# A change to a kernel

A Trainium2 kernel in Tile for eight cores. Each change is traced through the code before it is run; then its result is given, and at the end why.

## The inputs

From the reference program:

~~~python
kernel_name = 'mk_seq_preln_d1_jaxref_r4_86093f'
~~~

The reference program's inputs, by name, type and shape, before any split over the cores:

~~~text
L0_attn_hidden_states: bfloat16 [2, 2048, 256]
L0_attn_Wq: bfloat16 [256, 256]
L0_attn_bq: bfloat16 [256]
L0_attn_Wk: bfloat16 [256, 256]
L0_attn_bk: bfloat16 [256]
L0_attn_Wv: bfloat16 [256, 256]
L0_attn_bv: bfloat16 [256]
L0_attn_Ws: bfloat16 [256, 256]
L0_attn_bs: bfloat16 [256]
L0_ffn_Wg: bfloat16 [256, 8]
L0_ffn_bg: bfloat16 [8]
L0_ffn_W1: bfloat16 [8, 256, 1024]
L0_ffn_b1: bfloat16 [8, 1024]
L0_ffn_W2: bfloat16 [8, 1024, 256]
L0_ffn_b2: bfloat16 [8, 256]
~~~

## The kernel

This version passes the check below.

~~~python
import numpy as np
import concourse.bass as bass
from concourse import mybir
from concourse.masks import make_identity
from concourse.kernels.custom_comms.mesh import tile_mesh_allgather_device
BF = mybir.dt.bfloat16
F32 = mybir.dt.float32
I32 = mybir.dt.int32
AF = mybir.ActivationFunctionType
ALU = mybir.AluOpType
AX = mybir.AxisListType
ET = mybir.EngineType
EPS = 1e-5
NE = 8
def input_shard_spec():
    return {"L0_attn_hidden_states": (None, ("core_a", "core_b", "hbm"), None)}
def kernel(tc, ins, outs):
    nc = tc.nc
    x = ins["L0_attn_hidden_states"]
    out = outs[0]
    V, S, T, G, SY = nc.vector, nc.scalar, nc.tensor, nc.gpsimd, nc.sync
    from contextlib import ExitStack
    es = ExitStack()
    const = es.enter_context(tc.sbuf_pool(name="const", bufs=1))
    work = es.enter_context(tc.sbuf_pool(name="work", bufs=2))
    ppool = es.enter_context(tc.sbuf_pool(name="probs", bufs=4))
    psC = es.enter_context(tc.psum_pool(name="psC", bufs=1))
    psM = es.enter_context(tc.psum_pool(name="psM", bufs=2))
    psS = es.enter_context(tc.psum_pool(name="psS", bufs=2))
    def misc(shape, dt=F32):
        return psM.tile(shape, dt, tag="m", name="m")
    def score_tile(shape=(128, 2, 512), dt=F32):
        return psS.tile(list(shape), dt, tag="sc", name="sc")
    es.enter_context(tc.manual_schedule(engines={ET.PE, ET.Activation, ET.SP}))
    def after(inst, other, cls=mybir.DependencyClass.NoSync):
        tc.add_manual_dep(
            inst.ins, other.ins.name,
            mybir.DependencyInfo(cls, mybir.DependencyReason.DATA),
            reason="keeps the first exchange ahead")
    wraw = {}
    xt = [const.tile([128, 2, 256], BF, name=f"xt{b}") for b in range(2)]
    def load_x(b):
        SY.dma_start(out=xt[b][:], in_=x[b].rearrange("(p j) d -> p j d", j=2))
    def load_w(n, eng):
        t = const.tile([128, 2, 256], BF, name="raw" + n)
        eng.dma_start(out=t[:], in_=ins["L0_attn_" + n].rearrange("(a p) e -> p a e", p=128))
        wraw[n] = t
    load_x(0)
    load_w("Wk", S)
    ident = const.tile([128, 128], BF, name="ident")
    identf = const.tile([128, 128], F32, name="identf")
    make_identity(nc, ident[:])
    KA = [[const.tile([128, 8, 256], BF, name=f"KA{b}{r}") for r in range(2)] for b in range(2)]
    VA = [[const.tile([128, 8, 2, 8, 18], BF, name=f"VA{b}{r}") for r in range(2)] for b in range(2)]
    flat = lambda t: t[:].rearrange("p r f -> p r f") if len(t.shape) == 3 else t[:].rearrange("p r j h d -> p r (j h d)")
    cm = tc.collective(replica_groups=[list(range(8))], shared_outs=[flat(t) for b in range(2) for t in KA[b] + VA[b]], sems=8)
    cc = cm.__enter__()
    vraw = const.tile([8, 128], BF, name="vraw")
    V.memset(vraw[:], 0.0)
    for i, n in enumerate(("L0_attn_bk", "L0_attn_bq", "L0_attn_bs")):
        G.dma_start(out=vraw[2 * i : 2 * i + 2, :], in_=ins[n].rearrange("(a p) -> a p", p=128))
    load_w("Wv", SY)
    load_w("Wq", S)
    load_w("Ws", SY)
    load_x(1)
    hm = np.zeros((128, 12), np.float32)
    for p in range(128):
        hm[p, (p // 16) % 4] = 1.0
    hm[:, 4:12] = np.arange(8)
    hmask = const.tile([128, 12], F32, name="hmask")
    SY.dma_start(out=hmask[:], in_=nc.inline_tensor(hm, name="hm")[:])
    vl = [const.tile([128, 2, 2, 8, 18], BF, name=f"vl{b}") for b in range(2)]
    kl = [const.tile([128, 2, 256], BF, name=f"kl{b}") for b in range(2)]
    for b in range(2):
        V.memset(vl[b][:, :, :, :, 16:18], 1.0)
    w1 = [const.tile([128, 2, 1024], BF, name=f"w1_{e}") for e in range(NE)]
    w2 = [const.tile([128, 8, 256], BF, name=f"w2_{e}") for e in range(NE)]
    vecs = const.tile([128, 128], BF, name="vecs")
    bv_bc = const.tile([128, 256], BF, name="bv_bc")
    bg_bc = const.tile([128, NE], BF, name="bg_bc")
    wg_bf = const.tile([128, 2, NE], BF, name="wg_bf")
    b2 = const.tile([NE, 256], BF, name="b2")
    xr = const.tile([128, 4, 256], F32, name="xr")
    wg = const.tile([128, 2, NE], F32, name="wg")
    def late_loads():
        SY.dma_start(out=vecs[0:64, :], in_=ins["L0_ffn_b1"].rearrange("e (c p) -> (e c) p", p=128))
        SY.dma_start(out=bv_bc[:], in_=ins["L0_attn_bv"][:].partition_broadcast(128))
        SY.dma_start(out=bg_bc[:], in_=ins["L0_ffn_bg"][:].partition_broadcast(128))
        SY.dma_start(out=wg_bf[:], in_=ins["L0_ffn_Wg"].rearrange("(a p) e -> p a e", p=128))
        SY.dma_start(out=b2[:], in_=ins["L0_ffn_b2"][:, :])
        for c in range(4):
            G.tensor_tensor(xr[:, c, :], xt[c // 2][:, c % 2, :], bv_bc[:], ALU.add)
        G.tensor_copy(wg[:], wg_bf[:])
    def weight_loads(behind):
        for e in range(NE):
            i = SY.dma_start(out=w1[e][:], in_=ins["L0_ffn_W1"][e].rearrange("(a p) f -> p a f", p=128))
            if e == 0:
                after(i, behind, mybir.DependencyClass.Sync)
        for e in range(NE):
            SY.dma_start(out=w2[e][:], in_=ins["L0_ffn_W2"][e].rearrange("(c p) d -> p c d", p=128))
    warm = const.tile([128, 1], F32, name="warm")
    epst = const.tile([128, 1], F32, name="epst")
    V.memset(warm[:], 1.0)
    V.memset(epst[:], EPS)
    S.activation(warm[:], warm[:], AF.Sqrt)
    def rstd_of(mv, n, tag):
        ve = work.tile([128, n], F32, tag=tag + "ve", name="ve")
        V.tensor_scalar(ve[:], mv[:, :, 1], EPS, None, ALU.add)
        sh = work.tile([128, n], I32, tag=tag + "sh", name="sh")
        V.tensor_scalar(sh[:], ve[:].bitcast(I32), 1, None, ALU.logical_shift_right)
        yi = work.tile([128, n], I32, tag=tag + "yi", name="yi")
        V.tensor_scalar(yi[:], sh[:], -1.0, float(0x5F3759DF), ALU.mult, ALU.add)
        y = yi[:].bitcast(F32)
        for it in range(2):
            t = work.tile([128, n], F32, tag=tag + "t", name="t")
            V.tensor_tensor(t[:], ve[:], y, ALU.mult)
            V.scalar_tensor_tensor(t[:], t[:], -0.5, y, ALU.mult, ALU.mult)
            y2 = work.tile([128, n], F32, tag=tag + f"y{it}", name="y2")
            V.scalar_tensor_tensor(y2[:], t[:], 1.5, y, ALU.add, ALU.mult)
            y = y2[:]
        return y
    xnT = [const.tile([128, 2, 256], BF, name=f"xnT{b}") for b in range(2)]
    def ln(b):
        st = work.tile([128, 2, 6], F32, tag="st", name="st")
        mv = work.tile([128, 2, 2], F32, tag="mv", name="mv")
        for j in range(2):
            V.bn_stats(st[:, j, :], xt[b][:, j, :])
        for j in range(2):
            V.bn_aggr(mv[:, j, :], st[:, j, :])
        sd = work.tile([128, 2], F32, tag="sd", name="sd")
        S.activation(sd[:], mv[:, :, 1], AF.Sqrt, bias=epst[:])
        rs = work.tile([128, 2], F32, tag="rs", name="rs")
        V.reciprocal(rs[:], sd[:])
        xn = work.tile([128, 2, 256], BF, tag="xn", name="xn")
        for j in range(2):
            V.tensor_scalar(xn[:, j, :], xt[b][:, j, :], mv[:, j, 0:1], rs[:, j : j + 1], ALU.subtract, ALU.mult)
        return xn
    def prep_tr(b, xn):
        ps = misc([128, 2, 256], BF)
        for j in range(2):
            for eb in range(2):
                T.transpose(ps[:, eb, j * 128 : (j + 1) * 128], xn[:, j, eb * 128 : (eb + 1) * 128], ident[:])
        V.tensor_copy(xnT[b][:], ps[:])
    def prep_k(b):
        ps = misc([128, 2, 256])
        for rt in range(2):
            for eb in range(2):
                T.matmul(ps[:, rt, :], wT["Wk"][:, eb, rt * 128 : (rt + 1) * 128], xnT[b][:, eb, :], start=eb == 0, stop=eb == 1)
        S.activation(kl[b][:, 0, :], ps[:, 0, :], AF.Identity, bias=bk[:, 0:1])
        V.tensor_scalar(kl[b][:, 1, :], ps[:, 1, :], bk[:, 1:2], None, ALU.add)
    def prep_v(b):
        ps = misc([128, 2, 256])
        for j in range(2):
            for eb in range(2):
                T.matmul(ps[:, j, :], xnT[b][:, eb, j * 128 : (j + 1) * 128], wT["Wv"][:, eb, :], start=eb == 0, stop=eb == 1)
        for rt in range(2):
            V.tensor_copy(vl[b][:, rt, :, :, 0:16], ps[:, :, rt * 128 : (rt + 1) * 128].rearrange("p j (h d) -> p j h d", d=16))
    def exchange(i, dst, src):
        inc = cc.remote_dma_broadcast_einops(flat(dst), src, remote_sem=cc.sems[i], repeat="R p f -> S p R f")
        cc.wait_inc(cc.sems[i], inc, acquire=[flat(dst)])
    def send_k(b, r):
        exchange(4 * b + r, KA[b][r], kl[b][:, r, :])
    def send_v(b, r):
        exchange(4 * b + 2 + r, VA[b][r], vl[b][:, r].rearrange("p j h d -> p (j h d)"))
    qx, qps, qth = {}, {}, {}
    def prep_q_mm(c):
        ps = misc([128, 4, 128])
        for k, n in enumerate(("Wq", "Ws")):
            for rt in range(2):
                for eb in range(2):
                    T.matmul(ps[:, 2 * k + rt, :], wT[n][:, eb, rt * 128 : (rt + 1) * 128], xnT[c // 2][:, eb, (c % 2) * 128 : (c % 2 + 1) * 128], start=eb == 0, stop=eb == 1)
        qps[c] = ps
    def prep_q_act(c):
        ps = qps[c]
        th = work.tile([128, 2, 128], F32, tag="th", name="th", bufs=1)
        for rt in range(2):
            S.activation(th[:, rt, :], ps[:, 2 + rt, :], AF.Tanh, bias=hbs[:, rt : rt + 1], scale=0.5)
        q1 = work.tile([128, 2, 128], BF, tag="q1", name="q1")
        qm = work.tile([128, 2, 4, 128], BF, tag="qm", name="qm", bufs=1)
        t = work.tile([128, 2, 4, 128], BF, tag="qx", name="qx", bufs=4)
        s1 = work.tile([128, 2, 128], BF, tag="s1", name="s1")
        for rt in range(2):
            V.tensor_scalar(q1[:, rt, :], ps[:, rt, :], bq[:, rt : rt + 1], None, ALU.add)
        for j in range(4):
            V.tensor_scalar(qm[:, :, j, :], q1[:], hmask[:, j : j + 1], None, ALU.mult)
        for rt in range(2):
            V.tensor_scalar(s1[:, rt, :], th[:, rt, :], 0.05, 1.0, ALU.mult, ALU.add)
            last = V.tensor_tensor(t[:, rt], qm[:, rt], s1[:, rt : rt + 1, :].to_broadcast([128, 4, 128]), ALU.mult)
        qx[c] = t
        return last
    slots = [(c, g, j, rt) for c in range(4) for rt in range(2) for g in range(8) for j in range(2)]
    sc_tiles, p_tiles, accs = {}, {}, {}
    def emit_scores(k):
        c, g, j, rt = slots[k]
        ps = score_tile()
        for rg in range(2):
            sl = slice(64 * rg, 64 * rg + 64)
            T.matmul(ps[:, rg, :], KA[c // 2][rt][sl, g, j * 128 : (j + 1) * 128], qx[c][sl, rt, :, :], start=True, stop=True)
        sc_tiles[k] = ps
    def emit_exp(k):
        p = ppool.tile([128, 2, 512], BF, tag="p", name="p")
        S.activation(p[:], sc_tiles.pop(k)[:], AF.Exp, scale=0.25)
        p_tiles[k] = p
    def emit_ctx(k):
        c, g, j, rt = slots[k]
        if k % 32 == 0:
            accs[c] = [psC.tile([128, 16, 17], F32, tag=f"acc{h}", name=f"acc{h}") for h in range(2)]
        p = p_tiles.pop(k)
        for rg in range(2):
            for jj in range(4):
                h = rt * 8 + rg * 4 + jj
                for hf in range(2):
                    sl = slice(64 * hf, 64 * hf + 64)
                    last = T.matmul(
                        accs[c][hf][:, h, :],
                        p[sl, rg, jj * 128 : (jj + 1) * 128],
                        VA[c // 2][rt][sl, g, j, h - 8 * rt, 0:17],
                        start=(k % 32 == 0 and rg == 0 and jj == 0),
                        stop=(k % 32 == 31 and rg == 1 and jj == 3),
                        skip_group_check=True,
                    )
        return last
    x2, x2n, xm, xf, wt, acc, hpre, lg = {}, {}, {}, {}, {}, {}, {}, {}
    def post_norm(c):
        a0, a1 = accs.pop(c)
        cs = work.tile([128, 16, 17], F32, tag="cs", name="cs", bufs=1)
        V.tensor_copy(cs[:], a0[:])
        V.tensor_tensor(cs[:], cs[:], a1[:], ALU.add)
        rc = work.tile([128, 16], F32, tag="rc", name="rc")
        V.reciprocal(rc[:], cs[:, :, 16])
        t = work.tile([128, 16, 16], F32, tag="x2", name="x2")
        V.tensor_tensor(t[:], cs[:, :, 0:16], rc[:].unsqueeze(2).to_broadcast([128, 16, 16]), ALU.mult)
        tf = t[:].rearrange("p h d -> p (h d)")
        V.tensor_tensor(tf, tf, xr[:, c, :], ALU.add)
        x2[c] = tf
        st = work.tile([128, 6], F32, tag="st2", name="st2")
        V.bn_stats(st[:], tf)
        mv = work.tile([128, 1, 2], F32, tag="mv2", name="mv2")
        V.bn_aggr(mv[:, 0, :], st[:])
        rs = rstd_of(mv[:], 1, "m")
        n = work.tile([128, 256], F32, tag="x2n", name="x2n", bufs=1)
        V.tensor_scalar(n[:], tf, mv[:, 0, 0:1], rs[:, 0:1], ALU.subtract, ALU.mult)
        x2n[c] = n
    def post_tr(c):
        ps = misc([128, 2, 128])
        for eb in range(2):
            T.transpose(ps[:, eb, :], x2n[c][:, eb * 128 : (eb + 1) * 128], identf[:])
        f = work.tile([128, 2, 128], F32, tag="xf", name="xf")
        V.tensor_copy(f[:], ps[:])
        b = work.tile([128, 2, 128], BF, tag="xm", name="xm")
        V.tensor_copy(b[:], f[:])
        xf[c], xm[c] = f, b
    def gate_mm(c):
        ps = misc([128, NE])
        for eb in range(2):
            T.matmul(ps[:], xf[c][:, eb, :], wg[:, eb, :], start=eb == 0, stop=eb == 1)
        l = work.tile([128, NE], F32, tag="l", name="l")
        V.tensor_tensor(l[:], ps[:], bg_bc[:], ALU.add)
        m8 = work.tile([128, 8], F32, tag="m8", name="m8")
        V.max(m8[:], l[:])
        nmd = work.tile([128, 1], F32, tag="nmd", name="nmd")
        V.tensor_scalar(nmd[:], m8[:, 0:1], m8[:, 1:2], -0.5, ALU.add, ALU.mult)
        ix = work.tile([128, 8], mybir.dt.uint32, tag="ix", name="ix")
        V.max_index(ix[:], m8[:], l[:])
        fx = work.tile([128, 2], F32, tag="fx", name="fx")
        V.tensor_copy(fx[:], ix[:, 0:2])
        mk = work.tile([128, NE], F32, tag="mk", name="mk")
        V.tensor_scalar(mk[:], hmask[:, 4:12], fx[:, 0:1], 0.5, ALU.is_equal, ALU.mult)
        mk2 = work.tile([128, NE], F32, tag="mk2", name="mk2")
        V.tensor_scalar(mk2[:], hmask[:, 4:12], fx[:, 1:2], 0.5, ALU.is_equal, ALU.mult)
        V.tensor_tensor(mk[:], mk[:], mk2[:], ALU.add)
        lg[c] = (l, nmd, mk)
    def gate_act(c):
        l, nmd, mk = lg[c]
        ex = work.tile([128, NE], F32, tag="ex", name="ex")
        S.activation(ex[:], l[:], AF.Tanh, bias=nmd[:])
        w = const.tile([128, NE], F32, name=f"w{c}")
        V.scalar_tensor_tensor(w[:], ex[:], 1.0, mk[:], ALU.add, ALU.mult)
        wt[c] = w
    def post_b2(c):
        ps = misc([NE, 128])
        T.transpose(ps[:], wt[c][:], identf[:])
        wb = work.tile([NE, 128], BF, tag="wb", name="wb")
        V.tensor_copy(wb[:], ps[:])
        lg[c] = wb
    def post_b2b(c):
        ps2 = misc([128, 256])
        T.matmul(ps2[:], lg[c][:], b2[:], start=True, stop=True)
        a = const.tile([128, 256], F32, name=f"accum{c}")
        V.tensor_tensor(a[:], ps2[:], x2[c], ALU.add)
        acc[c] = a
    def w1_half(c, e, hf, full=False):
        if e == 0 and (hf == 0):
            hpre[c] = work.tile([128, NE, 8, 128], BF, tag="hpre", name="hpre", bufs=2)
        n = 8 if full else 4
        ps = score_tile((128, 8, 128)) if full else misc([128, 4, 128])
        f0 = 0 if full else hf * 4
        for f in range(n):
            for eb in range(2):
                T.matmul(ps[:, f, :], w1[e][:, eb, (f0 + f) * 128 : (f0 + f + 1) * 128], xm[c][:, eb, :], start=eb == 0, stop=eb == 1)
        V.tensor_tensor(
            hpre[c][:, e, f0 : f0 + n, :], ps[:],
            b1T[:, e * 8 + f0 : e * 8 + f0 + n].unsqueeze(2).to_broadcast([128, n, 128]), ALU.add)
    def gelu(c, e, n=2):
        v = hpre[c][:, e : e + n, :, :]
        S.activation(v, v, AF.Gelu)
    obs = {}
    def w2_exp(c, e):
        ps = misc([128, 256])
        for f in range(8):
            T.matmul(ps[:], hpre[c][:, e, f, :], w2[e][:, f, :], start=f == 0, stop=f == 7)
        dst = acc[c]
        if e == NE - 1:
            dst = obs[c] = work.tile([128, 256], BF, tag="ob", name="ob")
        V.scalar_tensor_tensor(dst[:], ps[:], wt[c][:, e : e + 1], acc[c][:], ALU.mult, ALU.add)
    every = const.tile([128, 4, 8, 256], BF, name="every")
    outv = out.rearrange("b (r p j) d -> b j p r d", r=8, j=2)
    def send(c):
        tile_mesh_allgather_device(tc, every[:, c, :, :], obs[c][:], "R p f -> S p R f", replica_groups=[list(range(8))])
        SY.dma_start(out=outv[c // 2, c % 2], in_=every[:, c, :, :])
    wT = {}
    def weight_T(n, eng):
        ps = score_tile((128, 2, 256), BF)
        for rb in range(2):
            for eb in range(2):
                T.transpose(ps[:, eb, rb * 128 : (rb + 1) * 128], wraw[n][:, rb, eb * 128 : (eb + 1) * 128], ident[:])
        t = const.tile([128, 2, 256], BF, name=n + "T")
        (S.copy if eng is S else V.tensor_copy)(t[:], ps[:])
        wT[n] = t
    xn0 = ln(0)
    weight_T("Wk", S)
    ps = misc([128, 8], BF)
    T.transpose(ps[:], vraw[:], ident[0:8, 0:8])
    vT = const.tile([128, 8], F32, name="vT")
    S.copy(vT[:], ps[:])
    bk, bq = vT[:, 0:2], vT[:, 2:4]
    prep_tr(0, xn0)
    prep_k(0)
    send_k(0, 0)
    weight_T("Wv", S)
    prep_v(0)
    send_v(0, 0)
    send_k(0, 1)
    send_v(0, 1)
    hbs = const.tile([128, 2], F32, name="hbs")
    V.tensor_scalar(hbs[:], vT[:, 4:6], 0.5, None, ALU.mult)
    xn1 = ln(1)
    weight_T("Wq", S)
    weight_T("Ws", V)
    prep_q_mm(0)
    S.activation(warm[:], warm[:], AF.Exp)
    prep_q_act(0)
    prep_tr(1, xn1)
    prep_k(1)
    for r in range(2):
        send_k(1, r)
    prep_v(1)
    for r in range(2):
        send_v(1, r)
    cm.__exit__(None, None, None)
    late_loads()
    make_identity(nc, identf[:])
    emit_scores(0)
    emit_scores(1)
    b1T = const.tile([128, 64], F32, name="b1T")
    def load_b1():
        ps = misc([128, 64], BF)
        T.transpose(ps[:], vecs[0:64, :], ident[0:64, 0:64])
        V.tensor_copy(b1T[:], ps[:])
    bg = {}
    def at(k, f, *a):
        bg.setdefault(k, []).append((f, a))
    for c in range(1, 4):
        at(c * 4, prep_q_mm, c)
        at(c * 4 + 2, prep_q_act, c)
    at(26, load_b1)
    for c in range(3):
        k0 = (c + 1) * 32
        at(k0 + 1, post_norm, c)
        at(k0 + 8, post_tr, c)
        at(k0 + 9, gate_mm, c)
        at(k0 + 12, gate_act, c)
        at(k0 + 14, post_b2, c)
        at(k0 + 16, post_b2b, c)
        for i in range(16):
            at(k0 + 10 + 2 * i if c < 2 else k0 + 13 + i, w1_half, c, i // 2, i % 2)
    kb = 32 * 3 + 10
    late = []
    for c in range(2):
        for e in range(0, NE, 2):
            at(kb, gelu, c, e)
            for ee in (e, e + 1):
                if c == 1 and ee >= 4:
                    late.append((c, ee))
                else:
                    at(kb, w2_exp, c, ee)
    at(kb, send, 0)
    for i, (c, ee) in enumerate(late):
        at(kb + 1 + i, w2_exp, c, ee)
    at(kb + 1 + len(late), send, 1)
    LAG = 1
    for k in range(128):
        if 2 <= k + 1 < 128:
            emit_scores(k + 1)
        emit_exp(k)
        if k >= LAG:
            last = emit_ctx(k - LAG)
            if k == LAG + 1:
                weight_loads(last)
        for f, a in bg.get(k, []):
            f(*a)
    for k in range(128 - LAG, 128):
        emit_ctx(k)
    post_norm(3)
    for e in range(0, NE, 2):
        gelu(2, e)
        w2_exp(2, e)
        w2_exp(2, e + 1)
        if e == 2:
            post_tr(3)
    for e in range(NE + 2):
        if e < NE:
            w1_half(3, e, 0, full=True)
        if e == 0:
            gate_mm(3)
        if 1 <= e <= NE:
            gelu(3, e - 1, 1)
        if e == 1:
            gate_act(3)
            post_b2(3)
            send(2)
        if e == 2:
            post_b2b(3)
        if e >= 2:
            w2_exp(3, e - 2)
    send(3)
    es.close()
~~~

## The check

Each version is built for the chip and then run in the instruction-level simulator with its race detector on. The run must end, and the outputs must be finite and agree with the reference within bounds. A version can fail by a data race, a semaphore race, a deadlock, NaN or inf, wrong values, a read of memory that it has not written, or a refusal by the build. The simulator fills memory that was never written with NaN and refuses most reads of bytes that still belong to an earlier tile. Tile gives a tile its slot at its first write; tiles of one tag take their slots in the order in which the code first writes them, while other ready work may be reordered; a deadlock over slots is found when the kernel is built.

## Change 1, to the kernel above

~~~diff
--- before.py
+++ after.py
@@ -11,6 +11,7 @@
 AX = mybir.AxisListType
 ET = mybir.EngineType
 EPS = 1e-5
+LIMIT = 60.0
 NE = 8
 def input_shard_spec():
     return {"L0_attn_hidden_states": (None, ("core_a", "core_b", "hbm"), None)}
@@ -52,8 +53,9 @@
     make_identity(nc, ident[:])
     KA = [[const.tile([128, 8, 256], BF, name=f"KA{b}{r}") for r in range(2)] for b in range(2)]
     VA = [[const.tile([128, 8, 2, 8, 18], BF, name=f"VA{b}{r}") for r in range(2)] for b in range(2)]
+    NK = const.tile([128, 8, 2], F32, name="NK")
     flat = lambda t: t[:].rearrange("p r f -> p r f") if len(t.shape) == 3 else t[:].rearrange("p r j h d -> p r (j h d)")
-    cm = tc.collective(replica_groups=[list(range(8))], shared_outs=[flat(t) for b in range(2) for t in KA[b] + VA[b]], sems=8)
+    cm = tc.collective(replica_groups=[list(range(8))], shared_outs=[flat(t) for b in range(2) for t in KA[b] + VA[b]] + [NK[:]], sems=9)
     cc = cm.__enter__()
     vraw = const.tile([8, 128], BF, name="vraw")
     V.memset(vraw[:], 0.0)
@@ -63,16 +65,20 @@
     load_w("Wq", S)
     load_w("Ws", SY)
     load_x(1)
-    hm = np.zeros((128, 12), np.float32)
+    hm = np.zeros((128, 20), np.float32)
     for p in range(128):
         hm[p, (p // 16) % 4] = 1.0
     hm[:, 4:12] = np.arange(8)
-    hmask = const.tile([128, 12], F32, name="hmask")
+    for p in range(128):
+        hm[p, 12 + p // 16] = 1.0
+    hmask = const.tile([128, 20], F32, name="hmask")
     SY.dma_start(out=hmask[:], in_=nc.inline_tensor(hm, name="hm")[:])
     vl = [const.tile([128, 2, 2, 8, 18], BF, name=f"vl{b}") for b in range(2)]
     kl = [const.tile([128, 2, 256], BF, name=f"kl{b}") for b in range(2)]
     for b in range(2):
         V.memset(vl[b][:, :, :, :, 16:18], 1.0)
+    hb = const.tile([128, 8], BF, name="hb")
+    V.tensor_copy(hb[:], hmask[:, 12:20])
     w1 = [const.tile([128, 2, 1024], BF, name=f"w1_{e}") for e in range(NE)]
     w2 = [const.tile([128, 8, 256], BF, name=f"w2_{e}") for e in range(NE)]
     vecs = const.tile([128, 128], BF, name="vecs")
@@ -187,7 +193,74 @@
             V.tensor_scalar(s1[:, rt, :], th[:, rt, :], 0.05, 1.0, ALU.mult, ALU.add)
             last = V.tensor_tensor(t[:, rt], qm[:, rt], s1[:, rt : rt + 1, :].to_broadcast([128, 4, 128]), ALU.mult)
         qx[c] = t
-        return last
+        qs = work.tile([128, 2, 128], BF, tag="qs", name="qs", bufs=1)
+        V.tensor_tensor(qs[:], q1[:], s1[:], ALU.mult)
+        V.tensor_tensor(qsq[:, :, c * 128 : (c + 1) * 128], qs[:], qs[:], ALU.mult)
+    ksq = [const.tile([128, 2, 256], BF, name=f"ksq{b}") for b in range(2)]
+    qsq = const.tile([128, 2, 512], BF, name="qsq")
+    slow = const.tile([128, 4, 256], BF, name="slow")
+    use = const.tile([128, 256], mybir.dt.uint16, name="use")
+    V.memset(use[:], 0)
+    nk = const.tile([128, 2], F32, name="nk")
+    def guard_norms():
+        for b in range(2):
+            G.tensor_tensor(ksq[b][:], kl[b][:], kl[b][:], ALU.mult)
+        ps = misc([128, 2, 8, 8])
+        for rt in range(2):
+            for j in range(4):
+                T.matmul(ps[:, 0, 4 * rt + j, :], ksq[j // 2][:, rt, (j % 2) * 128 : (j % 2 + 1) * 128], hb[:], start=True, stop=True)
+                T.matmul(ps[:, 1, 4 * rt + j, :], qsq[:, rt, j * 128 : (j + 1) * 128], hb[:], start=True, stop=True)
+        V.tensor_reduce(nk[:], ps[:].rearrange("p k a h -> p k (a h)"), AX.X, ALU.max)
+        inc = cc.remote_dma_broadcast_einops(NK[:], nk[:], remote_sem=cc.sems[8], repeat="R p f -> S p R f")
+        cc.wait_inc(cc.sems[8], inc, acquire=[NK[:]])
+        cm.__exit__(None, None, None)
+    flag = const.tile([1, 1], I32, name="flag")
+    def guard_flag():
+        g2 = work.tile([128, 2], F32, tag="g2", name="g2")
+        V.tensor_reduce(g2[:], NK[:].rearrange("p r k -> p k r"), AX.X, ALU.max)
+        ps = misc([1, 2, 128])
+        for k in range(2):
+            T.transpose(ps[:, k, :], g2[:, k : k + 1], identf[:])
+        m = work.tile([1, 2], F32, tag="gm", name="gm")
+        V.tensor_reduce(m[:], ps[:], AX.X, ALU.max)
+        V.tensor_scalar(flag[:], m[:, 0:1], m[:, 1:2], (4.0 * LIMIT) ** 2, ALU.mult, ALU.is_le)
+    def slow_rows(c, h):
+        rt, rg, jj = h // 8, (h % 8) // 4, h % 4
+        sl = slice(64 * rg, 64 * rg + 64)
+        K, VV = KA[c // 2][rt], VA[c // 2][rt]
+        scr = work.tile([128, 2, 16, 128], BF, tag="hpre", name="scr", bufs=2)
+        p, pT = scr[:, 0].rearrange("p a f -> p (a f)"), scr[:, 1]
+        mx = work.tile([128, 4], F32, tag="mx", name="mx")
+        def scores(i):
+            ps = misc([128, 512])
+            T.matmul(ps[:], qx[c][sl, rt, jj, :], K[sl, 2 * i : 2 * i + 2, :], start=True, stop=True)
+            return ps
+        for i in range(4):
+            V.tensor_reduce(mx[:, i : i + 1], scores(i)[:], AX.X, ALU.max)
+        m1 = work.tile([128, 1], F32, tag="m1", name="m1")
+        V.tensor_reduce(m1[:], mx[:], AX.X, ALU.max)
+        nm = work.tile([128, 1], F32, tag="nm", name="nm")
+        V.tensor_scalar(nm[:], m1[:], -0.25, None, ALU.mult)
+        for i in range(4):
+            S.activation(p[:, i * 512 : (i + 1) * 512], scores(i)[:], AF.Exp, bias=nm[:], scale=0.25)
+        for a in range(2):
+            pt = misc([128, 8, 128], BF)
+            for i in range(8):
+                T.transpose(pt[:, i, :], p[:, (8 * a + i) * 128 : (8 * a + i + 1) * 128], ident[:])
+            V.tensor_copy(pT[:, 8 * a : 8 * a + 8, :], pt[:])
+        ac = misc([128, 17])
+        for i in range(16):
+            T.matmul(ac[:], pT[:, i, :], VV[:, i // 2, i % 2, h % 8, 0:17], start=i == 0, stop=i == 15)
+        rc = work.tile([128, 1], F32, tag="src", name="src")
+        V.reciprocal(rc[:], ac[:, 16:17])
+        V.tensor_scalar(slow[:, c, h * 16 : (h + 1) * 16], ac[:, 0:16], rc[:], None, ALU.mult)
+    def guard():
+        fast = nc.values_load(flag[0:1, 0:1], min_val=0, max_val=1)
+        with tc.If(fast == 0, preferred_fallthrough_block=False):
+            V.memset(use[:], 1)
+            for c in range(4):
+                for h in range(16):
+                    slow_rows(c, h)
     slots = [(c, g, j, rt) for c in range(4) for rt in range(2) for g in range(8) for j in range(2)]
     sc_tiles, p_tiles, accs = {}, {}, {}
     def emit_scores(k):
@@ -231,6 +304,7 @@
         t = work.tile([128, 16, 16], F32, tag="x2", name="x2")
         V.tensor_tensor(t[:], cs[:, :, 0:16], rc[:].unsqueeze(2).to_broadcast([128, 16, 16]), ALU.mult)
         tf = t[:].rearrange("p h d -> p (h d)")
+        V.copy_predicated(tf, use[:], slow[:, c, :])
         V.tensor_tensor(tf, tf, xr[:, c, :], ALU.add)
         x2[c] = tf
         st = work.tile([128, 6], F32, tag="st2", name="st2")
@@ -313,11 +387,11 @@
         if e == NE - 1:
             dst = obs[c] = work.tile([128, 256], BF, tag="ob", name="ob")
         V.scalar_tensor_tensor(dst[:], ps[:], wt[c][:, e : e + 1], acc[c][:], ALU.mult, ALU.add)
-    every = const.tile([128, 4, 8, 256], BF, name="every")
+    every = const.tile([128, 2, 8, 256], BF, name="every")
     outv = out.rearrange("b (r p j) d -> b j p r d", r=8, j=2)
     def send(c):
-        tile_mesh_allgather_device(tc, every[:, c, :, :], obs[c][:], "R p f -> S p R f", replica_groups=[list(range(8))])
-        SY.dma_start(out=outv[c // 2, c % 2], in_=every[:, c, :, :])
+        tile_mesh_allgather_device(tc, every[:, c % 2, :, :], obs[c][:], "R p f -> S p R f", replica_groups=[list(range(8))])
+        SY.dma_start(out=outv[c // 2, c % 2], in_=every[:, c % 2, :, :])
     wT = {}
     def weight_T(n, eng):
         ps = score_tile((128, 2, 256), BF)
@@ -357,7 +431,6 @@
     prep_v(1)
     for r in range(2):
         send_v(1, r)
-    cm.__exit__(None, None, None)
     late_loads()
     make_identity(nc, identf[:])
     emit_scores(0)
@@ -374,6 +447,9 @@
         at(c * 4, prep_q_mm, c)
         at(c * 4 + 2, prep_q_act, c)
     at(26, load_b1)
+    at(16, guard_norms)
+    at(20, guard_flag)
+    at(31, guard)
     for c in range(3):
         k0 = (c + 1) * 32
         at(k0 + 1, post_norm, c)
~~~

### Trace

1. Hunks in order.
 - `LIMIT = 60.0`: a constant.
 - `NK` [128,8,2] F32 joins `shared_outs`; `sems=9`.
 - `hm`/`hmask` widen to 20 columns; `hb` [128,8] BF is a cast of columns 12:20.
 - `prep_q_act` loses its return value and gains `qs` (tag qs, one slot) and a slice of `qsq`.
 - New const tiles `ksq`, `qsq`, `slow`, `use`, `nk`, `flag`; new functions `guard_norms`, `guard_flag`, `slow_rows`, `guard`; PSUM tag "m", work tag "hpre".
 - `post_norm` gains `copy_predicated(tf, use, slow[:, c, :])`.
 - `every` shrinks from 4 entries to 2, indexed `c % 2`.
 - `cm.__exit__` moves into `guard_norms`; three background calls at k=16, 20, 31.

2. Mask and constants. `hm[p, 12 + p // 16]` reaches column 12+7=19, inside 20. `hmask[:, 0:4]` and `4:12` keep their meaning. `hb` reads `hmask` after its DMA, through a dependency on the tile. `sems[8]` is the ninth of nine. Closed.

3. Names and first writes. `qsq` is assigned in the function body before the first call `prep_q_act(0)`. Calls for c=1,2,3 come at k=6, 10, 14, each writing columns `c*128:(c+1)*128`; c=3 fills 384:512. `guard_norms` at k=16 reads all 512. `kl[0]`, `kl[1]` were fully written by `prep_k`. The removed `return last` fed nobody: `at(c * 4 + 2, prep_q_act, c)` discards it.

4. Operands of `guard_norms`. The GpSimd multiply uses `kl` and `ksq`, both in SBUF, so the ban on PSUM for that engine is not met. `ps` is 2*8*8*4 = 512 bytes, one bank. Sixteen matmuls each use `start=True` over 8 disjoint columns. The Trainium skill's PSUM page says a first matmul clears written-bits over the whole bank but leaves data, so earlier completed results survive; none of them accumulates again. `tensor_reduce` reads PSUM once and writes [128,2]. Closed.

5. The exchange of `nk`. Source [128,2], destination [128,8,2]: the pattern `R p f -> S p R f` fits. `wait_inc` acquires `NK` before `g2` reads it. Can cores wait on each other? Each core sends after its own k=16 matmuls, and those need only K/Q data already exchanged or local. PE then waits at k=20 for `g2`, which needs the others' k=16, never their k=20. No cycle.

6. Moved exit. Scores 0 and on now read `KA` while the collective is open. Each `exchange` already has `cc.wait_inc(..., acquire=[flat(dst)])`, and the score matmuls are emitted after it. The body of the exit is not printed. What the printed lines give is that ordering comes from acquire, and the `tile_mesh_allgather_device` calls start at k=106, after k=16.

7. `guard_flag`. Transposes turn [128,1] into [1,128] with `identf`, emitted after `make_identity(nc, identf[:])`. The PSUM tile is 1024 bytes. `m[:, 0:1]` times the pointer `m[:, 1:2]`, compared with 240² = 57600, gives 0 or 1 in I32. Is it the same on every core? `NK` holds all eight contributions, so the maximum is global and all cores branch alike. If scores stay below 60 after the 0.25 scale, the flag is 1; larger ones take the slow path, which is a max-subtracted softmax.

8. `slow_rows`, for the build and for the other branch. h=0: rt=0, rg=0, jj=0; h=9: rt=1, rg=0, jj=1; h=15: rt=1, rg=1, jj=3, rows 64:128. Score width is 2*256=512 fp32, exactly one bank. `pt` is 8*128*2 = 2048 bytes. Is the key order right? Chunk n of `p` is rank n//2, half n%2, and `VV[:, i // 2, i % 2, ...]` matches. `qx` is head-masked, so a 64-row contraction picks one head. `ac` accumulates 16 matmuls in a bank of its own. `scr` is 8192 bytes against hpre's 16384 in the same tag, so the slot does not grow. At k=31 no hpre tile exists; `hpre[0]` first appears at k=42.

9. Slots at the branch. The last outside "m" user is `load_b1` at k=26, already consumed by V. Inside, at most two "m" tiles are open, each read before the next pair is needed. Score tile 32 and `acc0`/`acc1` stay in psS and psC, which the branch does not touch. PSUM banks: psC 2, psM 2, psS 2*2=4, eight in total, unchanged.

10. SBUF space. Former const total: 2048+4096+768+16384+18432+256+48+2304+2048+65536+256+512+48+512+4096+64+64+2048+128+4096+16384+4096+296, about 144520 bytes. Work is about 58370 with hpre 32768 and qx 8192; probs 8192. The sum is near 211080 against about 212992, so the margin is thin. Growth: `NK` 64, hmask 32, `hb` 32, `ksq` 2048, `qsq` 2048, `slow` 2048, `use` 512, `nk`/`flag` 64, `qs` 512, small work tags 384 = 7744. `every` gives back 8192. Net -448, so the new total is below a passing one.

11. `every[:, c % 2]`. `send(2)` refills what `send(0)` stored from. Locally the store `SY.dma_start(... in_=every[:, c % 2, :, :])` is a read of that tile, and the second gather is a write to it, so a dependency exists. Could a peer write early? That needs a ready signal from the receiver; the helper's body is not printed. Collectives under the scheduler do have ready signals that peers wait for, and the receiver's signal can then carry the read-before-write edge. In time, `send(0)` is at k=106 and `send(2)` follows the loop's end; c=1 to c=3 is similar.

12. `copy_predicated`. `use` is memset to 0 at the top and to 1 only in the branch. `slow` is written only in the branch. On the fast path the instruction therefore names bytes never written, which hold NaN. Does that NaN reach `tf`? With mask 0 every element of `tf` is kept, and a predicated copy selects rather than multiplies. `slow` is in a one-slot const pool under its own name, so no earlier tile owns the bytes. The result is finite, provided the simulator judges the selected value and not the unselected operand; the Trainium skill does not say. The three operands are SBUF from partition 0, so the quadrant rule for two SBUF inputs holds.

13. Branch placement. `values_load` follows the write of `flag` at k=20 by eleven slots. SP's weight loads, issued at k=2, go to const tiles and wait for no slot, so SP reaches the branch. Both arms rejoin with generated waits.

14. Weighing. No printed line gives a race, cycle, overflow or wrong index. The riskiest new access is the read of unwritten `slow` on the fast path; `V.memset(use[:], 0)` keeps its NaN out of `tf`. Second is the reuse of `every`, closed by the store's dependency and the ready signals. A pass is expected, with residual risk of a NaN or unwritten-read report at the predicated copy.

Verdict before the run: it passes the check (chance of passing: 66 in 100).

### Result

The version read memory that it had not written, or went out of bounds.

~~~text
concourse.bass_interp.WorkerFailure: Worker process crashed during simulation: 1 (exit code 1), 2 (exit code 1), 3 (exit code 1), 4 (exit code 1), 5 (exit code 1), 6 (exit code 1), 7 (exit code 1), 8 (exit code 1)
Worker 1 raised RuntimeError: Attempt to read data for sbuf tensor slow_192 (id: 60) accessed memory that's uninitialized
(The other workers' errors are in this exception's `raised`, and on stderr.)
~~~

## Trying a fix

Step 12 found it, and step 14 kept it as residual risk: worker 1's tensor `slow_192` is `slow`, the data operand of `copy_predicated` in `post_norm`. A zero mask does not excuse the read. `slow` needs defined bytes on the fast path; `use` already has its memset.

~~~diff
--- before.py
+++ after.py
@@ -202,4 +202,5 @@
     use = const.tile([128, 256], mybir.dt.uint16, name="use")
     V.memset(use[:], 0)
+    V.memset(slow[:], 0.0)
     nk = const.tile([128, 2], F32, name="nk")
     def guard_norms():
~~~

The memset covers all four slices of `slow` before the branch and before any `post_norm`, so both paths read written bytes; with `use` at 0 the zeros are never selected. It adds no tile and no space, and the arm's later writes are ordered behind it by Tile. What remains is a fault that the crash hid, most likely at the reuse of `every` by `send(2)` and `send(3)`, whose helper's body is not printed. Chance of passing: 82 in 100.

The patched version passed the check.

The run confirms that the unwritten read of `slow` was what stopped this version, and that it hid no further fault that the check reports; the patched version was not run on a chip. The one added line removes the unwritten read: the operand is now written on both paths. It changes no value that reaches `tf`: with `use` at 0 the zeros are not selected, and the slow arm overwrites all of `slow`. So the line satisfies the check's rule on written bytes and leaves the computed result as it was meant to be. It gives up no part of the change and costs one more Vector instruction. No run took a measure of the slow arm's own values.

## Why change 1 failed

The deciding rule comes from the message: the bytes of a predicated copy's data operand must have been written before it is read, whatever the mask selects. Before the change no predicated copy and no conditional arm existed: `post_norm` read tiles that straight-line code had always written.

On a chip the fast path would likely be unharmed even without the memset: the unselected bytes are discarded if the instruction selects as its name says.

The trace in hindsight. Step 12 found the place and the bytes: "the instruction therefore names bytes never written, which hold NaN." It then made the pass depend on the check judging the selected value, and step 14 rested on `V.memset(use[:], 0)`, which writes the mask and not the data operand. The stated check already lists a read of memory that the version has not written as a failure separate from NaN.

Step 7 should have been joined to step 12: flag 1 is exactly the case without a writer. Its sentence that scores below 60 make the flag 1 is also false: `flag` compares the product of the largest squared norms of K and Q with 57600, so flag 1 implies scores of at most 60 (up to rounding), but small scores do not imply flag 1.

Step 10 holds: its const terms add to 144520, and the growth of 7744 bytes is less than the 8192 that `every` gives back. The patch adds no tile, so this still stands for the patched version.

Steps 9 and 11 named no fault, and the pass of the patched version, which keeps the reuse of `every`, showed none there.

To carry over. When a buffer is filled only inside a conditional arm and read after the join through a predicated copy, look for a write on the path that skips the arm; a zero mask does not make the operand unread for this checker.
